# A change to a kernel

A Trainium2 kernel in raw Bass. Each change is traced through the code before it is run; then its result is given, and at the end why.

## The inputs

The reference program's inputs, by name, type and shape:

~~~text
x: float32 [8, 512, 512]
ctx_1024: float32 [8, 120, 512]
g_xattn: float32 [1]
g_ffn: float32 [1]
L0_xattn_Wq: float32 [512, 512]
L0_xattn_bq: float32 [512]
L0_xattn_Wk: float32 [512, 512]
L0_xattn_bk: float32 [512]
L0_xattn_Wv: float32 [512, 512]
L0_xattn_bv: float32 [512]
L0_xattn_We: float32 [8, 512, 512]
L0_xattn_be: float32 [8, 512]
L0_xattn_Wo: float32 [512, 512]
L0_xattn_bo: float32 [512]
L0_ffn_w_gate: float32 [512, 8]
L0_ffn_w_expert: float32 [512, 512]
L0_ffn_b_expert: float32 [512]
~~~

## The kernel

This version passes the check below. Parts that the changes do not touch are left out, as marked.

~~~python
from contextlib import ExitStack
import concourse.bass as bass
from concourse import mybir
F32 = mybir.dt.float32
F32R = mybir.dt.float32r
F16 = mybir.dt.float16
BF16 = mybir.dt.bfloat16
U32 = mybir.dt.uint32
ALU = mybir.AluOpType
ACT = mybir.ActivationFunctionType
AX = mybir.AxisListType
P = 128
B, S, D = 8, 512, 512
SK = 120
H, DK = 16, 32
NE = 8
CAP = 100
NT = S // P
NK = D // P
HJ = P // DK
# ... lines 21 to 26 left out
FFN_SCALE = 64.0
# ... lines 28 to 33 left out
NX = 4
STACK = 3 * DK + 1
NW = 4
ACT_STACKS = ((2, 0), (2, 1))
STACK_DMAS = 3 * HJ - len(ACT_STACKS)
FAR = 1.0e6
def build(nc, x, ctx, g_xattn, g_ffn, Wq, bq, Wk, bk, Wv, bv, We, be, Wo, bo, w_gate, w_expert, b_expert, out):
    assert x.shape == (B, S, D) and ctx.shape == (B, SK, D) and H * DK == D
    x_rows = x.rearrange("b (t p) d -> b p t d", p=P)
    out_rows = out.rearrange("b (t p) d -> b p t d", p=P)
    out_flat = out.rearrange("b s d -> (b s) d")
    k_scratch = nc.dram_tensor("k_scratch", (B, 3 * DK, HJ, NK * SK), F16, kind="Internal").ap()
    with ExitStack() as st:
        def sb(name, shape, dt):
            return st.enter_context(nc.sbuf_tensor(name, shape, dt))
        def sem(name):
            return st.enter_context(nc.semaphore(name))
        xb = sb("xb", [P, NX, NT, D], F32)
        wqT_hi = sb("wqT_hi", [P, NK, D], F16)
        wqT_lo = sb("wqT_lo", [P, NK, D], F16)
# ... lines 54 to 60 left out
        ident = sb("ident", [P, P], F32)
# ... lines 62 to 90 left out
        place_iota = sb("place_iota", [P, CAP], F32)
# ... lines 92 to 120 left out
        xn_hi = sb("xn_hi", [P, NK, NT, P], F16)
        xn_lo = sb("xn_lo", [P, NK, NT, P], F16)
# ... lines 123 to 128 left out
        xn = sb("xn", [P, NT, D], F32)
        xnT_hi = sb("xnT_hi", [P, NK, S], F16)
        xnT_lo = sb("xnT_lo", [P, NK, S], F16)
        k_stack = sb("k_stack", [P, 2, HJ, NK * SK], F16)
        q_hi = sb("q_hi", [P, NK, S], F16)
        q_lo = sb("q_lo", [P, NK, S], F16)
        q_stack = sb("q_stack", [P, HJ, NK, S], F16)
# ... lines 136 to 144 left out
        choice = sb("choice", [P, NT, NE], BF16)
        l_sum = sb("l_sum", [P, NT], F32)
        gate = sb("gate", [P, NT], F32)
        place_all = sb("place_all", [P, NT, NE], F32)
        place = sb("place", [P, NT], F32)
        place_hot = sb("place_hot", [P, NT, CAP], F32)
# ... lines 151 to 156 stand in the diff
        coef = sb("coef", [CAP, NE], F32)
        row_shift = sb("row_shift", [CAP, NE], F32)
        bias_coef = sb("bias_coef", [CAP, NE], F32)
        last_gate = sb("last_gate", [P, NT], F32)
        ps = st.enter_context(nc.psum_tensor("ps", [P, 8, 512], F32))
        quad = ps[:, 0:4, :]
# ... lines 163 to 170 left out
        s_wt = {n: [sem(f"s_{n}{i}") for i in range(NK)] for n in ("wkT", "wvT", "wqT", "woT")}
# ... lines 172 to 178 left out
        s_x = [sem(f"s_xload{i}") for i in range(NX)]
# ... lines 180 to 187 left out
        s_xth = sem("s_xth")
        s_xtl = sem("s_xtl")
# ... lines 190 to 195 left out
        s_ms = sem("s_ms")
# ... lines 197 to 199 left out
        s_rq = sem("s_rq")
        s_rsk = sem("s_rsk")
        s_rsh = sem("s_rsh")
        s_sc = sem("s_sc")
# ... lines 204 to 215 left out
        s_x1 = sem("s_x1")
        s_st = sem("s_st")
        s_bn2 = sem("s_bn2")
        s_mv2 = sem("s_mv2")
# ... lines 220 to 226 stand in the diff
        s_mgh = sem("s_mgh")
        s_mgl = sem("s_mgl")
# ... lines 229 to 242 left out
        s_en = sem("s_en")
        s_tb = sem("s_tb")
# ... lines 245 to 251 left out
        s_wehi = sem("s_wehi")
        s_welo = sem("s_welo")
        s_ga = [sem(f"s_ga{e}") for e in range(NE)]
        s_txn = sem("s_txn")
        s_tt = sem("s_tt")
        s_thi = sem("s_thi")
        s_tlo = sem("s_tlo")
        s_tmm = sem("s_tmm")
        s_to = sem("s_to")
        s_sca = sem("s_sca")
        s_x2h = sem("s_x2h")
        s_x2l = sem("s_x2l")
        s_lm = sem("s_lm")
# ... lines 265 to 469 left out
        def run(over, order):
            for r in over:
# ... lines 472 to 479 stand in the diff
            n = tail_uses.index((kind, i))
            if n < 2:
                e.wait_ge(s_tab, B - 1 - n)
                return
            kind, i = tail_uses[n - 2]
# ... lines 485 to 495 stand in the diff
            return g0_b if b == B - 3 else g1_b
        def turn_rows(e, dst, src, s):
            e.dma_start(dst.rearrange("p k (t s) -> p (k t) s", t=NT), src.rearrange("p k t s -> p (k t s)"),
# ... lines 499 to 501 left out
        def _(e):
            def load(dst, src, s):
                e.dma_start(dst, src).then_inc(s, 16)
            def w_view(w):
                return w.rearrange("(t p) d -> p t d", p=P)
            def load_tiles(n, w):
                for i in range(NK):
                    load(slots[slot_of[n]][:, i, :], w[i * P:(i + 1) * P, :], s_wt[n][i])
            load(bias_rows[0:NK, :], bq.rearrange("(t p) -> t p", p=P), s_bqk)
            load(bias_rows[NK:2 * NK, :], bk.rearrange("(t p) -> t p", p=P), s_bqk)
            load(bias_rows[2 * NK:3 * NK, :], bo.rearrange("(t p) -> t p", p=P), s_bqk)
# ... lines 513 to 527 left out
            for ex in range(NE):
# ... lines 529 to 537 left out
                load(slots[slot], w_view(We[ex]), s_raw[slot])
                if ex == 2:
                    load(xb[:, 1, :, :], x_rows[1], s_x[1])
            e.wait_ge(s_pt, last_turn["woT"])
            load(xb[:, 2, :, :], x_rows[2], s_x[2])
            def turn_x(b):
                e.wait_ge(s_q, 4 * b)
                e.wait_ge(s_px, b)
                e.wait_ge(s_xhi, 4 * b)
# ... lines 547 to 559 stand in the diff
                    if ok(r - 1):
                        e.wait_ge(s_st, 16 * r)
# ... lines 562 to 564 left out
                    if ok(r + 3):
                        load(xb[:, (r + 3) % NX, :, :], x_rows[r + 3], s_x[(r + 3) % NX])
                    else:
                        load(xb[:, (r + 3) % NX, :, :], w_expert.rearrange("(k p) n -> p k n", p=P), s_we)
                if ok(r + 1):
                    e.wait_ge(s_sc, 4 * (r + 1))
                    e.wait_ge(s_qhi, 4 * (r + 2))
                    for part, src in ((0, q_hi), (2, q_hi), (1, q_lo)):
                        if part == 1:
                            e.wait_ge(s_qlo, 4 * (r + 2))
# ... lines 575 to 589 stand in the diff
            def mm(out_, a, b, start=True, stop=True, **kw):
                return e.matmul(out_, a, b, start=start, stop=stop, **kw)
            def prepare(_, i):
                u = units[i]
                for s_, n in u["needs"] + u["free"]:
                    e.wait_ge(s_, n)
# ... lines 596 to 599 left out
            def parts3(bank, a_hi, a_lo, b_hi, b_lo, hi_wait=None, lo_wait=None, steps_of=slice(None)):
# ... lines 601 to 607 left out
            def scores(b, g):
                if g == 0:
                    e.wait_ge(s_setv, SETV - 2)
                    e.wait_ge(s_set, SET + 2)
                    e.wait_ge(s_rq, 16 * STACK_DMAS * (b + 1))
# ... lines 613 to 621 left out
                ins.then_inc(s_sc, 1)
            def weight_sums(b, g):
# ... lines 624 to 629 left out
                for j in range(HJ):
                    row = slice(j * DK, (j + 1) * DK)
# ... lines 632 to 634 left out
            def value_sums(b, g):
                if g:
                    e.wait_ge(s_num, 4 * b + g)
                for j in range(HJ):
                    row = slice(j * DK, (j + 1) * DK)
                    col = g * P + j * DK
                    ins = mm(num_b[row, :], v_all[:, b, col:col + DK], probs[:, g % 2, j, :])
                ins.then_inc(s_val, 1)
            def values(b, g):
                weight_sums(b, g)
                value_sums(b, g)
            def gate_mix(b, _):
                if b == 0:
                    e.wait_ge(s_pxe, 2)
                    for s_, n in made["gateT"]:
                        e.wait_ge(s_, n)
                    for k in range(NK):
# ... lines 652 to 664 stand in the diff
                        ins = mm(bank[k * DK:(k + 1) * DK, :], w[:, part, k, :], a[:, k, :], start=(i == 0), stop=(i == 2))
                return ins
            def route_x(b, _):
                e.wait_ge(s_xth, 16 * b)
                e.wait_ge(s_xtl, 16 * b)
                if ok(b - 2):
                    e.wait_ge(s_x1, 4 * (b - 1))
                if b == 0:
                    e.wait_ge(s_route, 2)
                elif b == 1:
                    e.wait_ge(s_qhi, 4)
                    e.wait_ge(s_qlo, 4)
                route3(g0_b, 0, xnT_hi, xnT_lo).then_inc(s_px, 1)
# ... lines 678 to 691 left out
            def q_begin(b, g):
                if g == 0:
                    if b == 0:
                        first_units_over(e)
                    e.wait_ge(s_xth, 16 * b)
                    e.wait_ge(s_xtl, 16 * b)
                    if ok(b - 2):
                        e.wait_ge(s_x1, 4 * (b - 1) - 1)
# ... lines 700 to 712 left out
            def q_end(b, g):
                q_steps(b, g, slice(6, 3 * NK)).then_inc(s_q, 1)
# ... lines 715 to 717 left out
            def max_scores(b, g):
# ... lines 719 to 723 left out
                for t in range(NT):
                    for j in range(HJ):
                        row = slice(j * DK, (j + 1) * DK)
                        ins = mm(quad[:, j, t * SK:(t + 1) * SK], q_hi[row, g, t * P:(t + 1) * P], k_hi[row, b, g, :])
                ins.then_inc(s_ms, 1)
# ... lines 729 to 737 left out
            def mix_steps(b, t, steps_of):
                tok = slice(t * P, (t + 1) * P)
# ... lines 740 to 742 left out
            def mix_begin(b, t):
# ... lines 744 to 749 left out
                else:
                    e.wait_ge(s_x1, 4 * b + t - 1)
# ... lines 752 to 757 left out
            def mix_low(b, t):
                mix_steps(b, t, slice(2 * NK, 3 * NK)).then_inc(s_mix, 1)
# ... lines 760 to 766 left out
            def places(b, _):
                e.wait_ge(s_ch, b + 1)
                e.wait_ge(s_plr, b)
                if b == B - 2:
                    e.wait_ge(s_x1, 4 * (B - 1))
# ... lines 772 to 780 left out
            def table_rows(b, _):
                e.wait_ge(s_en, b + 1)
                e.wait_ge(s_tab, b)
                if b < B - 3:
                    e.wait_ge(s_x1, 4 * (b + 1) + 3)
                elif b == B - 3:
                    e.wait_ge(s_x1, 4 * (B - 1))
# ... lines 788 to 792 left out
                ins.then_inc(s_tb, 1)
# ... lines 794 to 800 left out
            run(range(0, B - 1), [
# ... lines 802 to 809 left out
                (mix_middle, 0, 2), (mix_low, 0, 2), (mix_high, 0, 3), (scores, 1, 0), (mix_low, 0, 3),
            ])
            def row_turn(_, x_):
                e.wait_ge(s_txn, x_ + 1)
                tail_bank_free(e, "row", x_)
                for k in range(NK):
                    ins = e.transpose(tail_bank("row", x_)[:, k * P:k * P + CAP], row_n[:, x_ % 4, k * P:(k + 1) * P],
                                      ident[0:CAP, 0:CAP])
                ins.then_inc(s_tt, 1)
            def expert3(bank, hi, lo):
                steps = [(hi(k), b(k)) for k in range(NK) for b in (lambda k: wqT_hi[:, k, :], lambda k: wqT_lo[:, k, :])]
                steps += [(lo(k), wqT_hi[:, k, :]) for k in range(NK)]
                for i, (a, b) in enumerate(steps):
                    ins = mm(bank, a, b, start=(i == 0), stop=(i == len(steps) - 1))
                return ins
# ... lines 825 to 855 stand in the diff
        def _(e):
            def act(out_, in_, func=ACT.Copy, **kw):
                return e.activation(out_, in_, func, **kw)
            def store_k(half):
                for s_, n in last_k[half]:
                    e.wait_ge(s_, n)
                for part, src in enumerate((k_hi, k_hi, k_lo)):
                    for j in range(HJ):
                        bs = slice(half * HALF, (half + 1) * HALF)
                        e.dma_start(k_scratch[bs, part * DK:(part + 1) * DK, j, :].rearrange("b d s -> d b s"),
                                    src[j * DK:(j + 1) * DK, bs, :, :].rearrange("d b g s -> d b (g s)")
# ... lines 867 to 872 left out
            def x_hi(b, t):
                e.wait_ge(s_xn, 4 * b + t + 1)
                e.wait_ge(s_xth, 16 * (b - 1))
                act(xn_hi[:, :, t, :], xn[:, t, :].rearrange("p (k s) -> p k s", k=NK)).then_inc(s_xhi, 1)
# ... lines 877 to 899 left out
            def rden_high(b, _):
# ... lines 901 to 907 left out
            def attn_high(b, g):
# ... lines 909 to 912 left out
            def exp(b, g):
                if b == 0 and g == 0:
                    e.wait_ge(s_ws, NE - 1)
                e.wait_ge(s_sc, 4 * b + g + 1)
# ... lines 917 to 919 left out
            def q_high(b, g):
                e.wait_ge(s_q, 4 * b + g + 1)
                e.wait_ge(s_rq, 16 * STACK_DMAS * b)
                e.wait_ge(s_ms, 4 * b)
                act(q_hi[:, g, :], pair_b[g % 2], ACT.Identity, bias=bias_cols[:, g:g + 1]).then_inc(s_qhi, 1)
            def stack_q(b, i):
                part, j = ACT_STACKS[i]
                e.wait_ge(s_qhi, 4 * b + 4)
                e.wait_ge(s_sc, 4 * b)
                act(q_stack[part * DK:(part + 1) * DK, j, :, :],
                    q_hi[j * DK:(j + 1) * DK, :, :]).then_inc(s_rsk, 1)
# ... lines 931 to 939 left out
            def gate_exp(b, _):
                e.wait_ge(s_lsub, b + 1)
                act(l_exp[:, :, :], l_sub[:, :, :], ACT.Exp).then_inc(s_lexp, 1)
            def expert_high(b, _):
                if b == B - 1:
                    e.wait_ge(s_we, 16)
                    e.wait_ge(s_q, 4 * B)
                    act(wqT_hi[:, :, :], xb[:, B % NX, :, :], scale=FFN_SCALE).then_inc(s_wehi, 1)
# ... lines 948 to 952 left out
            def row_norm(_, x_):
                e.wait_ge(s_ga[x_], 16)
                e.wait_ge(s_row, 2)
                if x_ >= 4:
                    e.wait_ge(s_tt, x_ - 3)
# ... lines 958 to 977 stand in the diff
                (stack_q, 1, 0),
                (stack_q, 1, 1), late_unit(1), (x_hi, 2, 0), (x_hi, 2, 1), (shift_row, 1, 0), late_unit(2),
                (x_hi, 2, 2), (x_hi, 2, 3), late_unit(3), (exp, 1, 0), late_unit(4), late_unit(5),
            ])
            run(range(0, B - 1), [
                (exp, 0, 1), (value_out, 0, 0), (exp, 0, 2), (x_hi, 2, 0), (value_out, 0, 1), (x_hi, 2, 1),
                (route_x_out, 1, 0), (exp, 0, 3), (gate_mix_high, 0, 0), (q_high, 1, 0), (x_hi, 2, 2), (x_hi, 2, 3),
                (value_out, 0, 2), (value_out, 0, 3), (gate_exp, -1, 0),
                (q_high, 1, 1), (rden_high, 0, 0), (q_high, 1, 2), (attn_high, 0, 0), (attn_high, 0, 1),
                (attn_high, 0, 2), (attn_high, 0, 3), (q_high, 1, 3),
                (stack_q, 1, 0), (stack_q, 1, 1), (expert_high, 1, 0), (shift_row, 1, 0), (exp, 1, 0),
            ])
# ... lines 990 to 1001 stand in the diff
            e.memset(wgc[:, :, :], 0.0).then_inc(s_setv, 1)
            e.memset(den_sel[:, :, :], 0.0).then_inc(s_setv, 1)
# ... lines 1004 to 1007 left out
            for g in range(NK):
                e.tensor_tensor(head_sel[:, g, :].rearrange("p (j d) -> p j d", d=DK),
                                ident[:, g::DK].unsqueeze(2).to_broadcast([P, HJ, DK]),
                                ident[:, NK + g::DK].unsqueeze(2).to_broadcast([P, HJ, DK]),
                                ALU.add).then_inc(s_setv, 1)
            e.tensor_reduce(low_row[:, :], ident[:, :].rearrange("p (m o g) -> p o m g", o=2, g=NK)[:, 1, :, :],
# ... lines 1014 to 1016 left out
            e.tensor_reduce(gate_sum[:, :], ident[:, :].rearrange("p (k c) -> p c k", k=NK)[:, 0:2 * NE, :],
# ... lines 1018 to 1022 left out
            for part in (route_hi, route_lo):
                e.memset(part[:, :, :, :], 0.0).then_inc(s_setv, 1)
# ... lines 1025 to 1029 left out
            def stats1(b, t):
                e.wait_ge(s_x[b % NX], 16 * (b // NX + 1))
                if b:
                    e.wait_ge(s_mv1, 4 * b)
                e.bn_stats(bn_raw[:, 0, t, :], xb[:, b % NX, t, :]).then_inc(s_bn1, 1)
# ... lines 1035 to 1045 left out
            def normalise1(b, t):
# ... lines 1047 to 1050 left out
                e.tensor_scalar(xn[:, t, :], xb[:, b % NX, t, :], mv[:, b % 2, t, 0:1], rstd[:, b % 2, t:t + 1],
                                ALU.subtract, ALU.mult).then_inc(s_xn, 1)
            def x_lo(b, t):
                e.wait_ge(s_xhi, 4 * (b - 1) + t + 1)
                e.wait_ge(s_xtl, 16 * (b - 1))
                e.tensor_tensor(xn_lo[:, :, t, :], xn[:, t, :].rearrange("p (k s) -> p k s", k=NK),
                                xn_hi[:, :, t, :], ALU.subtract).then_inc(s_xlo, 1)
            for i in range(N_FIRST):
                prepare(0, i)
                if units[i]["done"] == made["wg_mean"]:
# ... lines 1061 to 1064 left out
                    e.scalar_tensor_tensor(out=route_lo[:, 0, :, 0:NE], in0=wgc[:, :, NE:2 * NE], scalar=GATE_SCALE,
                                           in1=route_hi[:, 0, :, 0:NE], op0=ALU.mult,
                                           op1=ALU.subtract).then_inc(s_route, 1)
# ... lines 1068 to 1076 left out
            def sum_low(_, __):
                e.wait_ge(s_sumh, 1)
                e.scalar_tensor_tensor(out=sum_lo[:, :, :], in0=w_sum[:, :, :], scalar=SUM_SCALE, in1=sum_hi[:, :, :],
                                       op0=ALU.mult, op1=ALU.subtract).then_inc(s_suml, 1)
# ... lines 1081 to 1092 left out
            def rden_low(b, _):
                e.wait_ge(s_rhi, b + 1)
                e.wait_ge(s_rec, b + 1)
                e.scalar_tensor_tensor(out=rden_both[:, :], in0=rden[:, :], scalar=low_row[:, 0:1],
                                       in1=rden_hi[:, :], op0=ALU.mult, op1=ALU.subtract).then_inc(s_rlo, 1)
            def divide(b, g):
                e.wait_ge(s_bc, 4 * b + g + 1)
                e.tensor_tensor(attn[:, g, :], (den_b, num_b)[g % 2], attn[:, g, :], ALU.mult).then_inc(s_at, 1)
            def x1_tile(b, t):
                e.wait_ge(s_mix, 4 * b + t + 1)
                e.wait_ge(s_xbias, b + 1)
                row = xb[:, b % NX, t, :]
                e.scalar_tensor_tensor(out=row, in0=pair_b[t % 2], scalar=1.0 / (ATTN_SCALE * MIX_SCALE), in1=row,
                                       op0=ALU.mult, op1=ALU.add).then_inc(s_x1, 1)
            def stats2(b, t):
                e.wait_ge(s_x1, 4 * b + t + 1)
                e.wait_ge(s_mv2, 4 * b)
                e.bn_stats(bn_raw[:, 1, t, :], xb[:, b % NX, t, :]).then_inc(s_bn2, 1)
            def moments2(b, _):
                if ok(b - 2):
                    e.wait_ge(s_en, b - 1)
# ... lines 1114 to 1116 left out
            def moment2(b, t):
                e.wait_ge(s_bn2, 4 * b + t + 1)
                e.bn_aggr(mv[:, 2 + b % 2, t, :], bn_raw[:, 1, t, :]).then_inc(s_mv2, 1)
            def normalise2(b, t):
# ... lines 1121 to 1123 left out
                e.tensor_scalar(xn[:, t, :], xb[:, b % NX, t, :], mv[:, 2 + b % 2, t, 0:1],
                                rstd[:, 2 + b % 2, t:t + 1], ALU.subtract, ALU.mult).then_inc(s_x2n, 1)
            def q_low(b, g):
                e.wait_ge(s_qhi, 4 * b + g + 1)
                e.scalar_tensor_tensor(out=q_lo[:, g, :], in0=pair_b[g % 2], scalar=bias_cols[:, g:g + 1],
                                       in1=q_hi[:, g, :], op0=ALU.add, op1=ALU.subtract).then_inc(s_qlo, 1)
            def maxima(b, g):
                e.wait_ge(s_ms, 4 * b + g + 1)
# ... lines 1132 to 1139 left out
            def wide(a):
                return a.unsqueeze(2).to_broadcast([P, NT, NE])
            def route_sum(b, _):
# ... lines 1143 to 1148 left out
            def logit_sum(b, _):
# ... lines 1150 to 1154 left out
            def logit_gap(b, _):
# ... lines 1156 to 1159 left out
                e.tensor_tensor(l_sub[:, :, :], l_dif[:, :, :], wide(rstd[:, 2 + b % 2, :]), ALU.mult).then_inc(s_lsub, 1)
            def choose(b, _):
                e.wait_ge(s_lsub, b + 1)
                flat = "p t e -> p (t e)"
                link(e.scalar_tensor_tensor(out=ranked[:, :, :].rearrange(flat), in0=l_sub[:, :, :].rearrange(flat),
                                            scalar=0.0, in1=rank8[:, :, :].rearrange(flat),
                                            op0=ALU.is_equal, op1=ALU.mult))
                link(e.tensor_reduce(top_rank[:, :], ranked[:, :, :], AX.X, ALU.max))
                link(e.tensor_tensor(choice[:, :, :], ranked[:, :, :], wide(top_rank[:, :]), ALU.is_equal))
                for t in range(NT):
                    nxt = base_cnt[:, b % 2, t + 1, :] if t + 1 < NT else base_cnt[:, (b + 1) % 2, 0, :]
                    ins = e.tensor_tensor(nxt, base_cnt[:, b % 2, t, :], choice[:, t, :], ALU.add)
# ... lines 1172 to 1175 left out
            def gate_value(b, _):
                e.wait_ge(s_lexp, b + 1)
                e.wait_ge(s_en, b)
                link(e.tensor_reduce(l_sum[:, :], l_exp[:, :, :], AX.X, ALU.add))
                e.reciprocal(gate[:, :], l_sum[:, :]).then_inc(s_gt, 1)
            def gate_mix_low(b, _):
                if b == 0:
                    e.wait_ge(s_mgh, 1)
# ... lines 1184 to 1194 stand in the diff
                pl = places_bank(b)[:, 0:NT * NE].rearrange("p (t e) -> p t e", e=NE)
# ... lines 1196 to 1211 stand in the diff
                flat = "p w e -> p (w e)"
                tab = table[:, :, :].rearrange(flat)
                e.tensor_tensor(tab, table_bank(b)[0:CAP, 0:NW * NE], tab, ALU.add).then_inc(s_tab, 1)
# ... lines 1215 to 1223 left out
            run(range(0, B - 1), [
                (logit_sum, -1, 0), (stats1, 2, 0), (stats1, 2, 1), (stats1, 2, 2), (stats1, 2, 3), (moments1, 2, 0),
                (add_table, -2, 0), (stats2, -1, 2), (stats2, -1, 3), (moments2, -1, 0),
                (normalise1, 2, 0), (normalise1, 2, 1), (normalise1, 2, 2), (normalise1, 2, 3),
                (logit_gap, -1, 0), (choose, -1, 0), (x_lo, 2, 0), (x_lo, 2, 1), (gate_mix_low, 0, 0), (q_low, 1, 0),
                (x_lo, 2, 2), (x_lo, 2, 3), (read_places, -1, 0),
                (reciprocal, 0, 0), (maxima, 1, 0), (rden_low, 0, 0), (q_low, 1, 1),
                (divide, 0, 0), (divide, 0, 1), (q_low, 1, 2), (divide, 0, 2), (divide, 0, 3), (maxima, 1, 1),
# ... lines 1232 to 1238 stand in the diff
                link(e.tensor_scalar(far[:, :], table[:, 0, :], 0.0, FAR, ALU.is_equal, ALU.mult))
                e.scalar_tensor_tensor(out=row_ix[:, :], in0=far[:, :], scalar=-1.0, in1=table[:, 0, :],
# ... lines 1241 to 1243 left out
                e.tensor_scalar(coef[:, :], table[:, 1, :], tanh_g[0:CAP, 1:2], 1.0 / FFN_SCALE,
                                ALU.mult, ALU.mult).then_inc(s_row, 1)
                e.tensor_scalar(bias_coef[:, :], table[:, 1, :], tanh_g[0:CAP, 1:2], None, ALU.mult).then_inc(s_row, 1)
# ... lines 1247 to 1254 stand in the diff
            def row_bias(_, x_):
                e.wait_ge(s_bex, 16)
                e.wait_ge(s_txn, x_ + 1)
                e.wait_ge(s_row, 4)
                e.scalar_tensor_tensor(out=rows[:, x_, :], in0=b_bc[0:CAP, :], scalar=bias_coef[:, x_:x_ + 1],
                                       in1=rows[:, x_, :], op0=ALU.mult, op1=ALU.add).then_inc(s_rb, 1)
            def row_out(_, x_):
                e.wait_ge(s_tmm, x_ + 1)
                e.wait_ge(s_rb, x_ + 1)
                e.scalar_tensor_tensor(out=rows[:, x_, :], in0=quad[0:CAP, x_ % 4, :], scalar=coef[:, x_:x_ + 1],
                                       in1=rows[:, x_, :], op0=ALU.mult, op1=ALU.add).then_inc(s_to, 1)
            def last_attn_low(b, g):
                e.wait_ge(s_ahi, 4 * b + g + 1)
                e.wait_ge(s_mix, 4 * b)
                e.wait_ge(s_pat, b)
                e.tensor_tensor(attn_lo[:, g, :], attn[:, g, :], attn_hi[:, g, :],
# ... lines 1271 to 1279 stand in the diff
                                       op0=ALU.is_lt, op1=ALU.mult).then_inc(s_lc, 1)
                e.wait_ge(s_lc, 1)
                e.tensor_scalar(last_gate[:, :], last_coef[:, :], tanh_g[:, 1:2], None, ALU.mult).then_inc(s_lc, 1)
                e.wait_ge(s_lc, 2)
                e.tensor_scalar(last_coef[:, :], last_gate[:, :], 1.0 / FFN_SCALE, None, ALU.mult).then_inc(s_lc, 1)
            def last_bias(b, t):
                e.wait_ge(s_bex, 16)
                e.wait_ge(s_x2n, t + 1)
                e.wait_ge(s_lc, 2)
                row = xb[:, b % NX, t, :]
                e.scalar_tensor_tensor(out=row, in0=b_bc[:, :], scalar=last_gate[:, t:t + 1], in1=row,
                                       op0=ALU.mult, op1=ALU.add).then_inc(s_lb, 1)
            def last_out(b, t):
                e.wait_ge(s_lm, t + 1)
                e.wait_ge(s_lb, t + 1)
                e.wait_ge(s_lc, 3)
                row = xb[:, b % NX, t, :]
# ... lines 1297 to 1320 stand in the diff
            n = [0]
            def made_const(ins):
                n[0] += 1
                ins.then_inc(s_set, 1)
            made_const(e.memset(ident[:, :], 0.0))
            e.wait_ge(s_set, 1)
            made_const(e.affine_select(out=ident[:, :], in_=ident[:, :], compare_op=ALU.not_equal, fill=1.0,
# ... lines 1328 to 1335 left out
            made_const(e.iota(place_iota[:, :], pattern=[[1, CAP]], base=1, channel_multiplier=0,
# ... lines 1337 to 1345 left out
            def rsqrt(done_mv, s_ve, s_rs, mean_var, tmp, dst, half_c):
                e.tensor_scalar(tmp, mean_var, EPS, None, ALU.add).then_inc(s_ve, 1)
                e.wait_ge(s_ve, done_mv)
                e.tensor_tensor(dst, tmp, half_c, ALU.pow).then_inc(s_rs, 1)
# ... lines 1350 to 1357 left out
            def rstd2(b, _):
                e.wait_ge(s_mv2, 4 * b + 4)
                e.wait_ge(s_en, max(0, b - 1))
                e.wait_ge(s_lsub, max(0, b - 1))
                rsqrt(b + 1, s_ve2, s_rs2, mv[:, 2 + b % 2, :, 1], veps[:, 2, :], rstd[:, 2 + b % 2, :], neg_half[:, :])
            def last_rstd2(b, half):
                t = slice(2 * half, 2 * half + 2)
                if half == 0:
                    e.wait_ge(s_en, b - 1)
                    e.wait_ge(s_lsub, b - 1)
                e.wait_ge(s_mv2, 4 * b + 2 * half + 2)
# ... lines 1369 to 1392 left out
            def attn_low(b, g):
# ... lines 1394 to 1396 left out
                e.tensor_tensor(attn_lo[:, g, :], attn[:, g, :], attn_hi[:, g, :],
                                ALU.subtract).then_inc(s_alo, 1)
            def add_bias(b, _):
                e.wait_ge(s_setv, SETV)
                e.wait_ge(s_xn, 4 * b + 4)
                for t in range(NT):
                    row = xb[:, b % NX, t, :]
                    ins = e.tensor_tensor(row, row, mix_bias[:, :], ALU.add)
# ... lines 1405 to 1412 left out
            clear_rows(0, 0)
            run(range(2, B - 2), batch)
# ... lines 1415 to 1421 stand in the diff
                    out=rows[:, x_, :], out_offset=None, in_=out_flat[0:(B - 1) * S, :],
                    in_offset=bass.IndirectOffsetOnAxis(ap=row_ix[:, x_:x_ + 1], axis=0),
# ... lines 1424 to 1454 left out
~~~

## The check

Each version is built for the chip and then run in the instruction-level simulator with its race detector on. The run must end, and the outputs must be finite and agree with the reference within bounds. A version can fail by a data race, a semaphore race, a deadlock, NaN or inf, wrong values, a read of memory that it has not written, or a refusal by the build. The simulator fills memory that was never written with NaN and refuses most reads of bytes that still belong to an earlier tile.

## Change 1, to the kernel above

~~~diff
--- before.py
+++ after.py
@@ -151,6 +151,13 @@
         token = sb("token", [P, NT], F32)
         entry = sb("entry", [P, NT, NW, NE], F32)
         row_n = xb[0:CAP, (B - 3) % NX, :, :]
+        def blocks(a):
+            return a.rearrange("p k s -> p (k s)").rearrange("p (n s) -> p n s", s=P)
+        row_parts = [a[:, :, :, :].rearrange("p k t s -> p (k t s)").rearrange("p (x c) -> p x c", c=D)
+                     for a in (xn_hi, xn_lo)]
+        row_turned = [blocks(q_stack[:, i, :, :]) for i in (0, 1)]
+        x2_parts = [q_stack[:, i, :, :] for i in (2, 3)]
+        x2_turned = [blocks(a[:, :, :]) for a in (q_hi, q_lo)]
         last_coef = sb("last_coef", [P, NT], F32)
         far = sb("far", [CAP, NE], F32)
         row_ix = sb("row_ix", [CAP, NE], U32)
@@ -220,7 +227,8 @@
         s_ve2 = sem("s_ve2")
         s_rs2 = sem("s_rs2")
         s_x2n = sem("s_x2n")
-        s_x2t = sem("s_x2t")
+        s_x2t = [[sem(f"s_x2t{part}{pair}") for part in ("h", "l")] for pair in range(2)]
+        s_rowt = [[sem(f"s_rowt{part}{pair}") for part in ("h", "l")] for pair in range(2)]
         s_route = sem("s_route")
         s_sd1 = sem("s_sd1")
         s_mg = sem("s_mg")
@@ -472,8 +480,7 @@
                 for step, ahead, arg in order:
                     if ok(r + ahead):
                         step(r + ahead, arg)
-        tail_uses = ([("row", i) for i in range(4)] + [("mix", i) for i in range(4)]
-                     + [("row", 4), ("x2", 0), ("row", 5), ("x2", 1), ("x2", 2), ("row", 6), ("x2", 3), ("row", 7)])
+        tail_uses = [("row", i) for i in range(4)] + [("mix", i) for i in range(4)]
         def tail_bank(kind, i):
             return pair_b[tail_uses.index((kind, i)) % 2]
         def tail_bank_free(e, kind, i):
@@ -485,11 +492,8 @@
             if kind == "row":
                 e.wait_ge(s_thi, i + 1)
                 e.wait_ge(s_tlo, i + 1)
-            elif kind == "mix":
+            else:
                 e.wait_ge(s_x1, 4 * (B - 1) + i + 1)
-            else:
-                e.wait_ge(s_x2h, i + 1)
-                e.wait_ge(s_x2l, i + 1)
         def places_bank(b):
             return den_b if b == B - 1 else g1_b if b == B - 2 else g0_b
         def table_bank(b):
@@ -547,13 +551,26 @@
                 turn_rows(e, xnT_hi, xn_hi, s_xth)
                 e.wait_ge(s_xlo, 4 * b)
                 turn_rows(e, xnT_lo, xn_lo, s_xtl)
+            def store_tiles(b, tiles):
+                for t in tiles:
+                    e.wait_ge(s_x1, 4 * b + t + 1)
+                    load(out_rows[b][:, t, :], xb[:, b % NX, t, :], s_st)
+            def turn_pairs(dst, src, ready, s_):
+                for pair in range(2):
+                    for part in range(2):
+                        e.wait_ge(ready[part][0], ready[part][1] + 2 * pair + 2)
+                        e.dma_start(dst[part][:, 8 * pair:8 * (pair + 1), :],
+                                    src[part].rearrange("p x c -> p (x c)")[:, 8 * P * pair:8 * P * (pair + 1)],
+                                    transpose=True).then_inc(s_[pair][part], 16)
             first_units_over(e)
             for r in range(-1, B):
                 if ok(r + 1):
                     slot = (r + 1) % 2
                     e.wait_ge(s_sc, 4 * max(0, r))
                     load(k_stack[0:3 * DK, slot, :, :], k_scratch[r + 1], s_ks[slot])
-                if 1 <= r < B:
+                if r == B - 1:
+                    store_tiles(B - 2, (2, 3))
+                elif r >= 1:
                     e.wait_ge(s_x1, 4 * r)
                     load(out_rows[r - 1], xb[:, (r - 1) % NX, :, :], s_st)
                 if 0 <= r <= B - 3:
@@ -575,15 +592,20 @@
                         for j in range(HJ):
                             if (part, j) not in ACT_STACKS:
                                 load(q_stack[part * DK:(part + 1) * DK, j, :, :], src[j * DK:(j + 1) * DK, :, :], s_rq)
+                    if r == B - 2:
+                        store_tiles(r, (0, 1))
                     e.wait_ge(s_sh, r + 2)
                     load(q_stack[3 * DK:STACK, :, :, :].rearrange("o j g s -> o (j g) s"),
                          shift[:, :], s_rsh)
                 if ok(r + 2):
                     turn_x(r + 2)
+            e.wait_ge(s_sc, 4 * B)
+            turn_pairs(row_turned, row_parts, ((s_thi, 4), (s_tlo, 4)), s_rowt)
+            turn_pairs(x2_turned, x2_parts, ((s_x2h, 0), (s_x2l, 0)), s_x2t)
             for t in range(NT):
                 e.wait_ge(s_lo, t + 1)
                 load(out_rows[B - 1][:, t, :], xb[:, (B - 1) % NX, t, :], s_ls)
-            e.wait_ge(s_st, 16 * (B - 1))
+            e.wait_ge(s_st, 16 * (B - 2 + NT))
             e.wait_ge(s_ls, 16 * NT)
         @block.tensor
         def _(e):
@@ -652,13 +674,6 @@
                         ins = e.transpose(g0_b[:, k * NE:(k + 1) * NE], partT[0:NE, k * P:(k + 1) * P],
                                           ident[0:NE, 0:NE])
                     ins.then_inc(s_mg, 1)
-            def x2_turn(b, t):
-                e.wait_ge(s_x2n, t + 1)
-                tail_bank_free(e, "x2", t)
-                for k in range(NK):
-                    ins = e.transpose(tail_bank("x2", t)[:, k * P:(k + 1) * P], xn[:, t, k * P:(k + 1) * P],
-                                      ident[:, :])
-                ins.then_inc(s_x2t, 1)
             def route3(bank, part, hi, lo):
                 for i, (w, a) in enumerate(((route_hi, hi), (route_lo, hi), (route_hi, lo))):
                     for k in range(NK):
@@ -825,31 +840,36 @@
             def row_product(_, x_):
                 if x_ == 0:
                     e.wait_ge(s_wehi, 1)
-                    e.wait_ge(s_welo, 1)
+                    e.wait_ge(s_welo, 2)
                     e.wait_ge(s_ex, 4 * B)
-                e.wait_ge(s_thi, x_ + 1)
-                e.wait_ge(s_tlo, x_ + 1)
-                if x_ >= 4:
+                if x_ < 4:
+                    e.wait_ge(s_thi, x_ + 1)
+                    e.wait_ge(s_tlo, x_ + 1)
+                    tok = slice(x_ * P, (x_ + 1) * P)
+                    hi, lo = (lambda k: xnT_hi[:, k, tok]), (lambda k: xnT_lo[:, k, tok])
+                else:
+                    for s_ in s_rowt[(x_ - 4) // 2]:
+                        e.wait_ge(s_, 16)
                     e.wait_ge(s_to, x_ - 3)
-                tok = slice((x_ % 4) * P, (x_ % 4 + 1) * P)
-                expert3(quad[:, x_ % 4, :], lambda k: xnT_hi[:, k, tok], lambda k: xnT_lo[:, k, tok]).then_inc(s_tmm, 1)
+                    hi, lo = ((lambda k, a=a: a[:, (x_ - 4) * NK + k, :]) for a in row_turned)
+                expert3(quad[:, x_ % 4, :], hi, lo).then_inc(s_tmm, 1)
             def last_product(_, t):
-                e.wait_ge(s_x2h, t + 1)
-                e.wait_ge(s_x2l, t + 1)
+                for s_ in s_x2t[t // 2]:
+                    e.wait_ge(s_, 16)
                 e.wait_ge(s_to, t + 5)
-                tok = slice(t * P, (t + 1) * P)
-                expert3(quad[:, t, :], lambda k: q_hi[:, k, tok], lambda k: q_lo[:, k, tok]).then_inc(s_lm, 1)
+                hi, lo = ((lambda k, a=a: a[:, t * NK + k, :]) for a in x2_turned)
+                expert3(quad[:, t, :], hi, lo).then_inc(s_lm, 1)
             run([B - 1], [
                 (logits, -1, 0), (scores, 0, 1), (values, 0, 0), (table_rows, -2, 0), (scores, 0, 2), (values, 0, 1),
                 (places, -1, 0),
-                (scores, 0, 3), (weight_sums, 0, 2), (table_rows, -1, 0), (value_sums, 0, 2), (values, 0, 3),
+                (scores, 0, 3), (weight_sums, 0, 2), (table_rows, -1, 0), (weight_sums, 0, 3), (value_sums, 0, 2),
+                (value_sums, 0, 3),
                 (row_turn, 0, 0), (spread_rden, 0, 0), (spread_rden, 0, 1), (row_turn, 0, 1), (row_product, 0, 0),
                 (spread_rden, 0, 2), (spread_rden, 0, 3), (row_turn, 0, 2), (row_product, 0, 1), (row_turn, 0, 3),
                 (mix_high, 0, 0), (mix_low, 0, 0), (mix_high, 0, 1), (mix_low, 0, 1), (route_attn, 0, 0),
                 (mix_high, 0, 2), (mix_low, 0, 2), (logits, 0, 0), (mix_high, 0, 3), (mix_low, 0, 3),
-                (row_product, 0, 2), (row_turn, 0, 4), (x2_turn, 0, 0), (row_product, 0, 3), (row_turn, 0, 5),
-                (x2_turn, 0, 1), (row_product, 0, 4), (x2_turn, 0, 2), (row_turn, 0, 6), (row_product, 0, 5),
-                (x2_turn, 0, 3), (row_turn, 0, 7), (row_product, 0, 6), (places, 0, 0), (row_product, 0, 7),
+                (row_product, 0, 2), (row_product, 0, 3), (row_product, 0, 4), (row_product, 0, 5), (row_product, 0, 6),
+                (places, 0, 0), (row_product, 0, 7),
                 (last_product, 0, 0), (last_product, 0, 1), (last_product, 0, 2), (last_product, 0, 3),
             ])
         @block.scalar
@@ -958,20 +978,21 @@
                 act(row_n[:, x_ % 4, :], rows[:, x_, :], ACT.Identity, scale=table[:, 3, x_:x_ + 1],
                     bias=row_shift[:, x_:x_ + 1]).then_inc(s_txn, 1)
             def row_high(_, x_):
+                if x_ >= 4:
+                    e.wait_ge(s_xth, 16 * (B - 1))
+                    e.wait_ge(s_txn, x_ + 1)
+                    act(row_parts[0][0:CAP, x_ - 4, :], row_n[:, x_ % 4, :]).then_inc(s_thi, 1)
+                    return
                 e.wait_ge(s_tt, x_ + 1)
-                if x_ >= 4:
-                    e.wait_ge(s_tmm, x_ - 3)
-                elif x_ == 0:
+                if x_ == 0:
                     e.wait_ge(s_q, 4 * B)
                     e.wait_ge(s_px, B)
-                act(xnT_hi[:, :, (x_ % 4) * P:(x_ % 4) * P + CAP],
+                act(xnT_hi[:, :, x_ * P:x_ * P + CAP],
                     tail_bank("row", x_).rearrange("p (k s) -> p k s", k=NK)[:, :, 0:CAP]).then_inc(s_thi, 1)
             def x2_high(b, t):
-                e.wait_ge(s_x2t, t + 1)
-                e.wait_ge(s_rq, 16 * STACK_DMAS * B)
-                e.wait_ge(s_ms, 4 * B)
-                act(q_hi[:, :, t * P:(t + 1) * P],
-                    tail_bank("x2", t).rearrange("p (k s) -> p k s", k=NK)).then_inc(s_x2h, 1)
+                e.wait_ge(s_x2n, t + 1)
+                e.wait_ge(s_sc, 4 * B)
+                act(x2_parts[0][:, t, :], xn[:, t, :]).then_inc(s_x2h, 1)
             late_unit = lambda i: (prepare, 1, N_FIRST + i)
             run([-1], [
                 (q_high, 1, 0), (route_x_out, 1, 0), (sum_high, 1, 0), (q_high, 1, 1), (q_high, 1, 2), (q_high, 1, 3),
@@ -990,12 +1011,11 @@
             run([B - 1], [
                 (exp, 0, 1), (value_out, 0, 0), (gate_exp, -1, 0), (exp, 0, 2), (value_out, 0, 1),
                 (exp, 0, 3), (value_out, 0, 2), (value_out, 0, 3),
-                (row_norm, 0, 0), (rden_high, 0, 0), (row_high, 0, 0), (row_norm, 0, 1), (attn_high, 0, 0),
+                (rden_high, 0, 0), (row_norm, 0, 0), (row_high, 0, 0), (row_norm, 0, 1), (attn_high, 0, 0),
                 (attn_high, 0, 1), (row_high, 0, 1), (row_norm, 0, 2), (attn_high, 0, 2), (attn_high, 0, 3),
-                (row_high, 0, 2), (row_norm, 0, 3), (row_high, 0, 3), (row_norm, 0, 4), (row_norm, 0, 5),
-                (row_norm, 0, 6), (row_norm, 0, 7), (gate_exp, 0, 0),
-                (row_high, 0, 4), (x2_high, 0, 0), (row_high, 0, 5), (x2_high, 0, 1), (x2_high, 0, 2),
-                (row_high, 0, 6), (x2_high, 0, 3), (row_high, 0, 7),
+                (row_high, 0, 2), (row_norm, 0, 3), (row_high, 0, 3), (row_norm, 0, 4), (row_high, 0, 4),
+                (row_norm, 0, 5), (row_high, 0, 5), (row_norm, 0, 6), (row_high, 0, 6), (row_norm, 0, 7), (row_high, 0, 7),
+                (x2_high, 0, 0), (x2_high, 0, 1), (x2_high, 0, 2), (x2_high, 0, 3), (gate_exp, 0, 0),
             ])
         @block.vector
         def _(e):
@@ -1184,11 +1204,11 @@
                     e.tensor_tensor(route_lo[:, 1, :, NE:2 * NE],
                                     g0_b[:, 0:NK * NE].rearrange("p (k e) -> p k e", k=NK),
                                     route_hi[:, 1, :, NE:2 * NE], ALU.subtract).then_inc(s_mgl, 1)
-            def expert_low(b, _):
-                if b == B - 1:
-                    e.wait_ge(s_wehi, 1)
-                    e.scalar_tensor_tensor(out=wqT_lo[:, :, :], in0=xb[:, B % NX, :, :], scalar=FFN_SCALE,
-                                           in1=wqT_hi[:, :, :], op0=ALU.mult, op1=ALU.subtract).then_inc(s_welo, 1)
+            def expert_low(_, half):
+                e.wait_ge(s_wehi, 1)
+                k = slice(2 * half, 2 * half + 2)
+                e.scalar_tensor_tensor(out=wqT_lo[:, k, :], in0=xb[:, B % NX, k, :], scalar=FFN_SCALE,
+                                       in1=wqT_hi[:, k, :], op0=ALU.mult, op1=ALU.subtract).then_inc(s_welo, 1)
             def read_places(b, _):
                 e.wait_ge(s_pl, b + 1)
                 e.wait_ge(s_ch, b + 1)
@@ -1196,16 +1216,19 @@
                 e.tensor_tensor(place_all[:, :, :], pl, choice[:, :, :], ALU.mult).then_inc(s_plr, 1)
                 e.wait_ge(s_plr, b + 1)
                 link(e.tensor_reduce(place[:, :], place_all[:, :, :], AX.X, ALU.add))
-            def enter(b, _):
+            def enter_rows(b, _):
                 e.wait_ge(s_gt, b + 1)
                 e.wait_ge(s_tb, b)
-                for t in range(NT):
-                    e.tensor_scalar(place_hot[:, t, :], place_iota[:, :], place[:, t:t + 1], None, ALU.is_equal)
                 link(e.tensor_scalar(token[:, :], token_iota[:, :], float(b * S), None, ALU.add))
                 e.tensor_tensor(entry[:, :, 0, :], choice[:, :, :], wide(token[:, :]), ALU.mult)
                 e.tensor_tensor(entry[:, :, 2, :], choice[:, :, :], wide(mv[:, 2 + b % 2, :, 0]), ALU.mult)
                 e.tensor_tensor(entry[:, :, 3, :], choice[:, :, :], wide(rstd[:, 2 + b % 2, :]), ALU.mult)
-                e.tensor_tensor(entry[:, :, 1, :], choice[:, :, :], wide(gate[:, :]), ALU.mult).then_inc(s_en, 1)
+                e.tensor_tensor(entry[:, :, 1, :], choice[:, :, :], wide(gate[:, :]), ALU.mult)
+            def enter_places(b, _):
+                e.wait_ge(s_tb, b)
+                for t in range(NT):
+                    ins = e.tensor_scalar(place_hot[:, t, :], place_iota[:, :], place[:, t:t + 1], None, ALU.is_equal)
+                ins.then_inc(s_en, 1)
             def add_table(b, _):
                 e.wait_ge(s_tb, b + 1)
                 e.wait_ge(s_tab, b)
@@ -1232,7 +1255,7 @@
                 (q_low, 1, 3),
                 (maxima, 1, 2), (x1_tile, 0, 0), (maxima, 1, 3), (x1_tile, 0, 1),
                 (route_sum, 0, 0), (stats2, 0, 0), (stats2, 0, 1), (x1_tile, 0, 2),
-                (gate_value, -1, 0), (enter, -1, 0), (expert_low, 1, 0), (x1_tile, 0, 3),
+                (gate_value, -1, 0), (enter_rows, -1, 0), (enter_places, -1, 0), (x1_tile, 0, 3),
             ])
             def row_index(_, __):
                 e.wait_ge(s_tab, B - 1)
@@ -1247,8 +1270,11 @@
             def row_lo(_, x_):
                 e.wait_ge(s_thi, x_ + 1)
                 if x_ >= 4:
-                    e.wait_ge(s_tmm, x_ - 3)
-                tok = slice((x_ % 4) * P, (x_ % 4) * P + CAP)
+                    e.wait_ge(s_xtl, 16 * (B - 1))
+                    e.tensor_tensor(row_parts[1][0:CAP, x_ - 4, :], row_n[:, x_ % 4, :], row_parts[0][0:CAP, x_ - 4, :],
+                                    ALU.subtract).then_inc(s_tlo, 1)
+                    return
+                tok = slice(x_ * P, x_ * P + CAP)
                 bank = tail_bank("row", x_).rearrange("p (k s) -> p k s", k=NK)[:, :, 0:CAP]
                 e.tensor_tensor(xnT_lo[:, :, tok], bank, xnT_hi[:, :, tok],
                                 ALU.subtract).then_inc(s_tlo, 1)
@@ -1271,9 +1297,7 @@
                                 ALU.subtract).then_inc(s_alo, 1)
             def x2_lo(_, t):
                 e.wait_ge(s_x2h, t + 1)
-                tok = slice(t * P, (t + 1) * P)
-                e.tensor_tensor(q_lo[:, :, tok], tail_bank("x2", t).rearrange("p (k s) -> p k s", k=NK),
-                                q_hi[:, :, tok], ALU.subtract).then_inc(s_x2l, 1)
+                e.tensor_tensor(x2_parts[1][:, t, :], xn[:, t, :], x2_parts[0][:, t, :], ALU.subtract).then_inc(s_x2l, 1)
             def last_coefs(b, _):
                 e.wait_ge(s_gt, b + 1)
                 e.scalar_tensor_tensor(out=last_coef[:, :], in0=place[:, :], scalar=CAP + 0.5, in1=gate[:, :],
@@ -1297,24 +1321,23 @@
                 e.scalar_tensor_tensor(out=row, in0=quad[:, t, :], scalar=last_coef[:, t:t + 1], in1=row,
                                        op0=ALU.mult, op1=ALU.add).then_inc(s_lo, 1)
             run([B - 1], [
-                (logit_sum, -1, 0), (stats2, -1, 2), (stats2, -1, 3), (moments2, -1, 0), (logit_gap, -1, 0),
-                (choose, -1, 0), (gate_value, -1, 0), (add_table, -2, 0), (read_places, -1, 0),
-                (enter, -1, 0), (add_table, -1, 0), (row_index, 0, 0),
+                (logit_sum, -1, 0), (stats2, -1, 2), (stats2, -1, 3), (moments2, -1, 0), (expert_low, 0, 0),
+                (logit_gap, -1, 0), (choose, -1, 0), (gate_value, -1, 0), (add_table, -2, 0), (enter_rows, -1, 0),
+                (read_places, -1, 0), (enter_places, -1, 0), (expert_low, 0, 1), (add_table, -1, 0), (row_index, 0, 0),
                 (reciprocal, 0, 0), (rden_low, 0, 0), (row_lo, 0, 0), (divide, 0, 0), (divide, 0, 1), (row_lo, 0, 1),
-                (last_attn_low, 0, 0), (last_attn_low, 0, 1), (divide, 0, 2), (divide, 0, 3), (row_bias, 0, 0),
-                (row_out, 0, 0), (last_attn_low, 0, 2), (last_attn_low, 0, 3), (row_lo, 0, 2), (row_bias, 0, 1),
-                (row_out, 0, 1), (row_lo, 0, 3), (row_bias, 0, 2),
-                (x1_tile, 0, 0), (stats2, 0, 0), (moment2, 0, 0), (row_bias, 0, 3),
-                (x1_tile, 0, 1), (stats2, 0, 1), (moment2, 0, 1), (route_sum, 0, 0),
+                (last_attn_low, 0, 0), (last_attn_low, 0, 1), (divide, 0, 2), (divide, 0, 3), (last_attn_low, 0, 2),
+                (last_attn_low, 0, 3), (row_lo, 0, 2), (row_bias, 0, 0), (row_out, 0, 0), (row_lo, 0, 3),
+                (row_bias, 0, 1), (row_out, 0, 1), (row_lo, 0, 4), (row_bias, 0, 2),
+                (x1_tile, 0, 0), (stats2, 0, 0), (moment2, 0, 0), (row_lo, 0, 5), (row_bias, 0, 3),
+                (x1_tile, 0, 1), (stats2, 0, 1), (moment2, 0, 1), (route_sum, 0, 0), (row_lo, 0, 6),
                 (x1_tile, 0, 2), (stats2, 0, 2), (moment2, 0, 2), (logit_sum, 0, 0),
-                (normalise2, 0, 0), (normalise2, 0, 1), (x1_tile, 0, 3), (stats2, 0, 3), (moment2, 0, 3),
-                (row_bias, 0, 4), (row_out, 0, 2), (normalise2, 0, 2), (normalise2, 0, 3), (logit_gap, 0, 0),
-                (choose, 0, 0), (row_lo, 0, 4), (x2_lo, 0, 0), (row_out, 0, 3), (row_lo, 0, 5), (x2_lo, 0, 1),
-                (gate_value, 0, 0), (row_bias, 0, 5), (row_out, 0, 4), (x2_lo, 0, 2), (row_lo, 0, 6), (row_bias, 0, 6),
-                (row_out, 0, 5), (x2_lo, 0, 3), (row_lo, 0, 7), (row_bias, 0, 7), (row_out, 0, 6),
-                (read_places, 0, 0), (last_coefs, 0, 0), (last_bias, 0, 0), (row_out, 0, 7), (last_bias, 0, 1),
-                (last_out, 0, 0), (last_bias, 0, 2), (last_out, 0, 1), (last_bias, 0, 3), (last_out, 0, 2),
-                (last_out, 0, 3),
+                (normalise2, 0, 0), (normalise2, 0, 1), (row_lo, 0, 7), (x1_tile, 0, 3), (stats2, 0, 3), (moment2, 0, 3),
+                (x2_lo, 0, 0), (x2_lo, 0, 1), (row_bias, 0, 4), (row_out, 0, 2), (normalise2, 0, 2), (normalise2, 0, 3),
+                (row_out, 0, 3), (x2_lo, 0, 2), (x2_lo, 0, 3), (row_bias, 0, 5), (logit_gap, 0, 0), (choose, 0, 0),
+                (row_out, 0, 4), (gate_value, 0, 0), (row_bias, 0, 6), (row_out, 0, 5), (row_bias, 0, 7),
+                (row_out, 0, 6), (read_places, 0, 0), (last_coefs, 0, 0), (last_bias, 0, 0), (row_out, 0, 7),
+                (last_bias, 0, 1), (last_out, 0, 0), (last_bias, 0, 2), (last_out, 0, 1), (last_bias, 0, 3),
+                (last_out, 0, 2), (last_out, 0, 3),
             ])
         @block.gpsimd
         def _(e):
@@ -1415,7 +1438,7 @@
             run([B - 2], [(rstd2, -1, 0)] + attn_lows + [(add_bias, 1, 0)])
             run([B - 1], [(rstd2, -1, 0)])
             e.wait_ge(s_clr, 1)
-            e.wait_ge(s_st, 16 * (B - 1))
+            e.wait_ge(s_st, 16 * (B - 2 + NT))
             e.wait_ge(s_row, 1)
             def gather(x_):
                 e.indirect_dma_start(
~~~

### Trace

1. Hunks in order.
- Adds views: `row_parts` over xn_hi/xn_lo, `row_turned` over q_stack 0 and 1, `x2_parts` over q_stack 2 and 3, `x2_turned` over q_hi/q_lo.
- `s_x2t` becomes four semaphores, and four `s_rowt` are added.
- `tail_uses` shrinks to 8 uses of pair_b, and `tail_bank_free` loses its x2 branch.
- Sync: batch B-2 is stored by tile on s_st, `turn_pairs` is added, and the final s_st total changes.
- Tensor: x2_turn goes; row_product and last_product read new operands; order changes, including weight_sums(0,3) before value_sums(0,2).
- Scalar: row_high and x2_high write fp16 rows; rden_high moves before row_norm 0.
- Vector: expert_low is halved, enter is split, row_lo and x2_lo are rewritten, and the last round is reordered.
- GpSimd: the s_st wait changes.

2. View shapes. xn_hi is [128,4,4,128], so 2048 fp16, cut to x=4 by c=512. `q_stack[:, i, :, :]` is [128,4,512], and `blocks` gives [128,16,128]. `turn_pairs` takes src columns 1024·pair to 1024·pair+1023 and dst blocks 8·pair to 8·pair+7. Pair 0 is therefore rows 4 and 5, pair 1 rows 6 and 7. Block n holds source columns 128n to 128n+127 transposed. Row 6, k=3 is block 11, source columns 1408 to 1535, which is x index 2, c 384 to 511. `a[:, (x_ - 4) * NK + k, :]` gives 2·4+3=11. For x2, `t * NK + k` is the same map. The operands are 2-byte, 128 partitions, SBUF destination, issued from SP, which the Trainium skill's DMA page asks of a transpose. Indices agree.

3. Does the transpose read unwritten bytes? row_high writes `row_parts[0][0:CAP, ...]`, partitions 0 to 99. Partitions 100 to 127 hold batch 7's xn_hi from x_hi and xn_lo from x_lo. They are finite, and those output columns land in PSUM partitions 100 to 127, while row_out reads `quad[0:CAP, ...]`. x2_parts are written on all 128 partitions. Nothing unwritten is read.

4. Is xn_hi free when row_high(4) writes it? `turn_x(r + 2)` runs for batches 1 to 7, so s_xth ends at 112; `e.wait_ge(s_xth, 16 * (B - 1))` is 112, the full total. Vector's x_lo(7) also read xn_hi; scalar has since run attn_high, which follows divide on vector, later than x_lo in vector order. row_lo waits s_xtl 112 before xn_lo. All readers are behind.

5. Is q_stack free? Its last readers are scores(7,0..3). Sync has `e.wait_ge(s_sc, 4 * B)`, 32, before the first DMA into slots 0 and 1, and x2_high has the same wait before slots 2 and 3. scores(7,0) itself waited for all s_rq increments, so the stacking DMAs are done too.

6. Is q_hi/q_lo free for the x2 DMA, now that x2_high's s_rq and s_ms waits are gone? The readers are the stack DMAs (s_rq, awaited inside scores), stack_q on scalar (into slots that scores reads), max_scores(7) and q_low. max_scores stands before scores(7,0) because the shift comes from maxima, and the TensorE page says matmuls complete in program order. q_low reads q_hi before its s_qlo, which sync waited for. s_sc 32 covers these.

7. Do the DMA waits cover their sources? For rows, pair 0 waits s_thi and s_tlo at 6, pair 1 at 8; counts run x+1, so rows 5 and 7 are in. For x2, 2 and 4. Each new semaphore receives one DMA of 16 and the consumer waits 16, so no two DMAs share a count. All transposes stand on the SP queue, hence one stream; the printed ACT DMAs are plain and the gathers carry no transpose.

8. row_n. row_norm(x≥4) waits s_tt x-3, at most 4, and row_turn 0..3 gives 4. Slot x%4 is written by row 4+i and never again, so row_high and row_lo (through s_thi) read settled data.

9. s_st. Rounds r=1..6 store batches 0..5, six increments of 16; batch 6 makes four. The total is 10, and B-2+NT = 10. The in-loop wait at r=5 is 80, with exactly five stores issued. Can `store_tiles(r, (0, 1))` at r=6 block s_rsh? It waits s_x1 25 and 26. mix of tiles 0 and 1 precedes scores(7,0) on the tensor queue, and vector's x1_tile(6,0..1) needs no shift. No cycle.

10. expert_low. `run` for the last round calls it with half 0 and 1, covering k 0..3; row_product(0) waits s_welo 2. s_wehi follows s_q 32, so the last q matmuls have finished with wqT_lo. xb slot 0 holds w_expert; row_n is slot 1, batch 6 slot 2, batch 7 slot 3.

11. enter split. enter_rows(6) waits s_gt 7 and s_tb 6 before rewriting entry; enter_places rewrites place_hot after s_tb 6 and raises s_en on its last instruction, behind the entry writes on a strict FIFO. place comes through read_places' `link`, which stands before enter_places in both lists. The token still goes through `link` before entry use. gate, mv and rstd are read before s_en.

12. weight_sums(7,3) before value_sums(7,2). probs slot 1 was last read by value_sums(7,1), already issued; value_sums(7,2) reads slot 0 and waits s_num 30 from value_out(7,1), which scalar has before exp(7,3). The waits of exp and weight_sums are left out; with two probs slots, nothing printed makes exp(7,3) need value_sums(7,2). rden_high still follows value_out(7,3), so attn is complete before divide.

13. Tail cycle test.
- row_turn 0,1 wait s_tab 7 and 6, both from add_table before row_index.
- mix_high(0) is use 4 and needs row 2's thi/tlo; vector has row_lo(2) before x1_tile(0). mix_high(1) needs row_lo(3), also earlier.
- row_product(4) needs s_rowt[0] and s_to 1; row_lo(5) precedes x1_tile(1). row_product(6) needs row_lo(7), before x1_tile(3), and s_to 3 from row_out(2).
- row_out(2) stands after x2_lo(0,1), which need x2_high 0,1 and normalise2 0,1, none of which needs a row product past row_product(1).
- places(7) needs s_ch 8: choose stands before row_out(4). gate_exp is last on scalar, after x2_high(3), whose normalise2 is before logit_gap. read_places(7) follows row_out(6), s_tmm 7, issued before places. row_product(7) needs s_to 4.
- last_product(0) needs s_to 5 and s_x2t[0], DMAs issued after the row pairs.
No cycle appears.

14. PSUM: quad[x%4] is rewritten for x≥4 after s_to x-3, and by last_product(t) after s_to t+5. den_b for places(7) comes after divide, whose results mix consumed. pair_b loses uses only.

15. Legality: row_lo and x2_lo have SBUF inputs starting at partition 0, so no quadrant mismatch. Seven extra semaphores are the sole growth; the total cannot be formed.

16. Weighing: no fault found. The riskiest new access is the DMA write over q_hi/q_lo and q_stack while earlier readers might remain, closed by `e.wait_ge(s_sc, 4 * B)`. Remaining doubt lies in left-out waits of exp, weight_sums and normalise2, and in any unseen alias of xn_hi. The forecast is that the version passes.

Verdict before the run: it passes the check (chance of passing: 80 in 100).

### Result

The version passed the check. It also gave the right result on a Trainium2 chip.

## Why change 1 passed

A near version failed with a semaphore race:

~~~text
SemaphoreRace: PE (I-4217) waits for semaphore $190 s_rowth >= 16, which can be met by SP (I-328) (incremented it to 16) and also by SP (I-332) (incremented it to 32): on hardware the wait may pass after either.
~~~

From that version to this one:

~~~diff
--- before.py
+++ after.py
@@ -228,6 +228,6 @@
         s_rs2 = sem("s_rs2")
         s_x2n = sem("s_x2n")
-        s_x2t = [sem("s_x2th"), sem("s_x2tl")]
-        s_rowt = [sem("s_rowth"), sem("s_rowtl")]
+        s_x2t = [[sem(f"s_x2t{part}{pair}") for part in ("h", "l")] for pair in range(2)]
+        s_rowt = [[sem(f"s_rowt{part}{pair}") for part in ("h", "l")] for pair in range(2)]
         s_route = sem("s_route")
         s_sd1 = sem("s_sd1")
@@ -562,5 +562,5 @@
                         e.dma_start(dst[part][:, 8 * pair:8 * (pair + 1), :],
                                     src[part].rearrange("p x c -> p (x c)")[:, 8 * P * pair:8 * P * (pair + 1)],
-                                    transpose=True).then_inc(s_[part], 16)
+                                    transpose=True).then_inc(s_[pair][part], 16)
             first_units_over(e)
             for r in range(-1, B):
@@ -849,12 +849,12 @@
                     hi, lo = (lambda k: xnT_hi[:, k, tok]), (lambda k: xnT_lo[:, k, tok])
                 else:
-                    for s_ in s_rowt:
-                        e.wait_ge(s_, 16 * ((x_ - 4) // 2 + 1))
+                    for s_ in s_rowt[(x_ - 4) // 2]:
+                        e.wait_ge(s_, 16)
                     e.wait_ge(s_to, x_ - 3)
                     hi, lo = ((lambda k, a=a: a[:, (x_ - 4) * NK + k, :]) for a in row_turned)
                 expert3(quad[:, x_ % 4, :], hi, lo).then_inc(s_tmm, 1)
             def last_product(_, t):
-                for s_ in s_x2t:
-                    e.wait_ge(s_, 16 * (t // 2 + 1))
+                for s_ in s_x2t[t // 2]:
+                    e.wait_ge(s_, 16)
                 e.wait_ge(s_to, t + 5)
                 hi, lo = ((lambda k, a=a: a[:, t * NK + k, :]) for a in x2_turned)
~~~

The easiest place to break is the count by which row_product learns that its transposed rows have landed. `turn_pairs` issues the pair 1 transpose after waiting for its source rows (`s_thi`, `s_tlo` at 8), not for pair 0's transpose, so both can be in flight.

In the near version both pairs of the high part used `s_rowth`: row_product(4) and (5) waited 16, (6) and (7) waited 32. The message shows the PE wait for 16 meetable by SP I-328 (to 16) and by SP I-332 (to 32); these are likely the high-part transposes of pair 0 and pair 1.

The deciding rule is in the Trainium skill's DMA page. A DMA's 16 is made of increments from engines that finish independently, so two in-flight DMAs on one semaphore can reach 16 before the first has fully landed. The message states the same ambiguity.

`.then_inc(s_[pair][part], 16)` with `for s_ in s_rowt[(x_ - 4) // 2]:` and `e.wait_ge(s_, 16)` gives each of the eight transposes its own semaphore, whose full total is the awaited value. The x2 side had the same sharing and has the same form now; the message names only `s_rowth`. The near version on a chip is not run.

The trace in hindsight. Step 7 decided it: "Each new semaphore receives one DMA of 16 and the consumer waits 16". Recounted: two pairs by two parts for rows and the same for x2, eight DMAs on eight semaphores. Step 12 rested on left-out waits of exp and weight_sums, step 5 did not see the wait for stack_q, step 7 saw only part of the gather call, and step 9 took the place of the mixes of tiles 0 and 1 from a partly unprinted list. The simulator pass settles the doubts about a cycle and a race in that program; the chip run shows a right result there.

To carry over. When one transfer is split into several DMAs that can be in flight together and consumers wait for a part, check that every increment of the awaited semaphore that a part's wait does not count is ordered after that wait or after the increments that it counts.
